# A change to a kernel

A Trainium2 kernel in raw Bass. Each change is traced through the code before it is run; then its result is given, and at the end why.

## The inputs

From the reference program:

~~~python
kernel_name = 'mk_lm_tower_d1_tok_ids256_r4_4ba8a2'
~~~

The reference program's inputs, by name, type and shape:

~~~text
x: int32 [4, 512]
fside_BS_continuous_positions: float32 [4, 512]
L0_tok_emb: float32 [64, 64]
L0_tok_locality_shapes: float32 [64, 4]
L0_tok_w1: float32 [128, 64, 7]
L0_tok_b1: float32 [128]
L0_tok_w2: float32 [64, 128, 5]
L0_tok_b2: float32 [64]
L0_tok_w3: float32 [1, 64, 3]
L0_tok_b3: float32 [1]
L0_tok_multiscale_widths: float32 [4]
L0_tok_scale_weights: float32 [4]
L0_attn_f_in_proj_w: float32 [256, 64]
L0_attn_f_in_proj_b: float32 [256]
L0_attn_f_x_proj_w: float32 [384, 128]
L0_attn_f_x_proj_b: float32 [384]
L0_attn_f_dt_bias: float32 [128]
L0_attn_f_A_log: float32 [128, 16]
L0_attn_f_D_skip: float32 [128]
L0_attn_f_out_proj_w: float32 [64, 128]
L0_attn_f_out_proj_b: float32 [64]
L0_attn_b_in_proj_w: float32 [256, 64]
L0_attn_b_in_proj_b: float32 [256]
L0_attn_b_x_proj_w: float32 [384, 128]
L0_attn_b_x_proj_b: float32 [384]
L0_attn_b_dt_bias: float32 [128]
L0_attn_b_A_log: float32 [128, 16]
L0_attn_b_D_skip: float32 [128]
L0_attn_b_out_proj_w: float32 [64, 128]
L0_attn_b_out_proj_b: float32 [64]
L0_attn_norm_w: float32 [64]
L0_attn_norm_b: float32 [64]
L0_attn_conv_w: float32 [64, 1, 3]
L0_attn_conv_b: float32 [64]
L0_ffn_attention_mask: float32 [8, 1, 1, 1024]
L0_ffn_wr: float32 [64, 1]
L0_ffn_br: float32 [1]
L0_ffn_w1: float32 [64, 256]
L0_ffn_b1: float32 [256]
L0_ffn_w2: float32 [256, 64]
L0_ffn_b2: float32 [64]
~~~

## The kernel

This version passes the check below. Parts that the changes do not touch are left out, as marked.

~~~python
from contextlib import ExitStack
import numpy as np
import concourse.bass as bass
from concourse import mybir
ALU = mybir.AluOpType
ACT = mybir.ActivationFunctionType
F32 = mybir.dt.float32
BF16 = mybir.dt.bfloat16
I32 = mybir.dt.int32
BATCH, SEQ, D = 4, 512, 64
VOCAB = 64
HID = 128
K1, K2, K3 = 7, 5, 3
KD = 3
SCALES = 4
ST = SEQ // 128
TILES = BATCH * ST
DI, HEADS, P_DIM, N_DIM = 128, 8, 16, 16
G = 4
PL = P_DIM // G
FF = 256
CAP = SEQ // 2 - 1
UNITS = 2 * BATCH
LN_EPS = 1e-5
ROUND = 1.5 * 2.0 ** 23
TWO_PI = 6.283185
RE = 6
RT = 6
RX = 5
EARLY = 18
SPLITS = 3
PAIRS = (K1 + 1) // 2
RC = 6
RD = 8
RS = 8
RH = 8
LEAD_DT, LEAD_DECAY, LEAD_DX = 3, 2, 2
LAG = 5
def columns(parts):
    at, out = 0, {}
    for name, n in parts:
        out[name] = (at, at + n)
        at += n
    return out, at
W128, W128_N = columns(
    [("tok_w1", PAIRS * HID), ("embloc", D + 4), ("tok_w2", K2 * D), ("tok_b1", 1), ("b3", 1), ("widths", SCALES), ("sw", SCALES), ("br", 1),
     ("ffn_w2", 2 * D), ("ffn_b1", 2)]
    + [(f"{d}_{n}", k) for d in "fb" for n, k in
       (("xp_dt", DI), ("xp_B", DI), ("xp_C", DI), ("in_bx", 1), ("in_bz", 1), ("xp_bdt", 1), ("dt_bias", 1),
        ("xp_bB", 1), ("xp_bC", 1), ("D_skip", 1), ("A_log", P_DIM), ("out_w", D))])
W64, W64_N = columns(
    [("w3", K3), ("b2", 1), ("norm_w", 1), ("norm_b", 1),
     ("conv_w", KD), ("conv_b", 1), ("ffn_w1", FF), ("wr", 128), ("ffn_b2", 1)]
    + [(f"{d}_{n}", k) for d in "fb" for n, k in (("in_wx", DI), ("in_wz", DI), ("out_b", 1))])
FIRST = PAIRS * HID + D + 4
C128, C128_N = columns(
    [("sel", PL * 128), ("ssum", PL * 32), ("tri", 128), ("place", TILES), ("eps", 1), ("one", 1), ("mean", D), ("centering", D),
     ("eye", D), ("vocab", 1)])
CG = 6
POST = 5
def make_plan():
    plan = {}
    def steps(v, u, s, *which):
        for k, n in which:
            at = (u + (s + k) // P_DIM, (s + k) % P_DIM) if 0 <= u < UNITS else (u, s + k)
            plan.setdefault(at, []).append((n, v))
    ln1 = ((0, "ln1_center"), (1, "ln1_square"), (2, "ln1_var"), (3, "ln1_rstd"), (4, "ln1_out"))
    front_in = ((0, "in_proj_x"), (1, "in_proj_z"))
    front = ((0, "silu"), (1, "x_proj_dt"), (2, "x_proj_B"), (2, "softplus_arg"), (3, "softplus_log"), (3, "x_proj_C"),
             (4, "C_out"), (3, "dt_log1p"), (3, "dt_out"), (4, "dtx_out"), (4, "dt_parts"), (5, "dtx_parts"))
    post_f = ((0, "gate"), (3, "out_proj"), (4, "ln2_square"), (5, "ln2_var"), (6, "ln2_rstd"), (7, "ln2_scale"),
              (10, "ln2_out"))
    post_b = ((0, "gate"), (3, "out_proj"), (4, "h2"), (7, "ln3_center"), (8, "ln3_square"), (9, "ln3_var"),
              (10, "ln3_rstd"), (10, "ln3_out"), (11, "residual"))
    ffn = ((0, "ffn_route"), (1, "ffn_route_copy"), (2, "ffn_col"), (3, "ffn_col_copy"), (4, "ffn_rank"),
           (7, "ffn_rank_sum"), (8, "ffn_mask"), (9, "ffn_up"), (10, "ffn_gelu"), (11, "ffn_down"), (12, "ffn_out"))
    last_ffn = ((0, "ffn_route"), (1, "ffn_route_copy"), (2, "ffn_col"), (3, "ffn_col_copy"), (4, "ffn_rank"),
                (6, "ffn_rank_sum"), (7, "ffn_mask"), (8, "ffn_up"), (9, "ffn_gelu"), (10, "ffn_down"), (11, "ffn_out"))
    last_post = ((0, "gate"), (1, "out_proj"), (2, "h2"), (3, "ln3_center"), (4, "ln3_square"), (5, "ln3_var"),
                 (6, "ln3_rstd"), (7, "ln3_out"), (8, "residual"))
    very_last_ffn = ((0, "ffn_route"), (1, "ffn_route_copy"), (2, "ffn_col"), (3, "ffn_col_copy"), (3, "ffn_up"),
                (3, "ffn_rank"), (4, "ffn_gelu"), (5, "ffn_rank_sum"), (6, "ffn_down"), (6, "ffn_mask"), (7, "ffn_out"))
    steps(0, -1, 0, *ln1)
    steps(0, -1, 5, *front_in)
    steps(0, -1, 7, *front)
    steps(1, -1, 11, *ln1)
    steps(1, -1, 16, *front_in)
    for v in range(UNITS):
        if v + 1 < UNITS:
            steps(v + 1, v, 0, *front)
        if v >= 1:
            steps(v - 1, v, POST, *(post_f if v - 1 < BATCH else post_b))
        if v + 2 < BATCH:
            steps(v + 2, v, 6, *ln1)
        if v < BATCH:
            steps(v, v, 11, (0, "conv"), (1, "conv_out"))
        if v == BATCH:
            steps(v, v, CG, (0, "conv_gelu"))
            for b in range(BATCH):
                steps(b, v + b, (CG + 3, 12, 5, 5)[b], (0, "conv_add"))
        if v - 2 >= BATCH:
            steps(v - 2, v, 3, *ffn)
        if v + 2 < UNITS:
            steps(v + 2, v, 14, *front_in)
    steps(UNITS - 2, UNITS, 0, *last_ffn)
    steps(UNITS - 1, UNITS, 0, *last_post)
    steps(UNITS - 1, UNITS, 9, *very_last_ffn)
    slots = [(-1, s) for s in range(EARLY)] + [(u, s) for u in range(UNITS) for s in range(P_DIM)]
    slots += [(UNITS, s) for s in range(32)]
    return plan, slots
PLAN, SLOTS = make_plan()
CORE_SLOTS = [slot for slot in SLOTS if slot[0] >= 0]
def run(kind, *tiles):
    return [(kind, t) for t in tiles]
TOKEN_ORDER = (
    run("hidden1", 0, 1) + run("amp_exponent", 0) + run("envelope", 0, 1) + run("hidden1", 2, 3) + run("wave", 0, 1)
    + run("envelope", 2, 3) + run("hidden2", 0, 1, 2, 3) + run("wave", 2, 3)
    + run("envelope", 4, 5) + run("wave", 4, 5) + run("context", 0)
    + run("envelope", 6, 7, 8) + run("wave", 6, 7, 8) + run("field_out", 0)
    + run("envelope", 9, 10) + run("slot", 1) + run("envelope", 11) + run("slot", 3)
    + run("wave", 9, 10, 11) + run("field_out", 1)
    + run("envelope", 12, 13) + run("wave", 12, 13) + run("envelope", 14, 15) + run("field_out", 2) + run("wave", 14, 15)
    + run("slot", *range(5, EARLY)) + run("field_out", 3))
SLOTS_PE = {5: range(0, 1), 7: range(1, 3), 8: range(3, 7), 13: range(7, 10), 14: range(10, 13), 15: range(13, EARLY)}
SLOTS_POOL = {8: range(0, 5), 14: range(5, EARLY)}
SLOTS_DVE = {15: range(0, EARLY)}
AMPS_AT = 6
def early(slots):
    return [step for s in slots for step in PLAN.get((-1, s), [])]
SHARED_FILLS = {"ln1_center": ["m1"], "ln1_var": ["v1"], "in_proj_x": ["xi"], "in_proj_z": ["z"], "x_proj_dt": ["dt"],
                "x_proj_B": ["B"],
                "x_proj_C": ["C"], "out_proj": ["o"], "ln2_var": ["v2"], "ln3_center": ["m3"], "ln3_var": ["v3"],
                "conv": ["cv"], "ffn_route": ["w"], "ffn_col": ["wc"], "ffn_rank_sum": ["rank"],
                "ffn_up": ["up0", "up1"], "ffn_down": ["y"]}
def number_fills():
    out, k = {}, 0
    for slot in SLOTS:
        for name, v in PLAN.get(slot, []):
            for product in SHARED_FILLS.get(name, []):
                out[product, v] = k
                k += 1
    return out
FILL = number_fills()
def build(nc, ids, w64, w128, pos, const, out):
    with ExitStack() as ctx:
        def sb(name, shape, dt=F32):
            return ctx.enter_context(nc.sbuf_tensor(name, shape, dt))
        def sem(name):
            return ctx.enter_context(nc.semaphore(name))
        bank = [ctx.enter_context(nc.psum_tensor(f"bank{i}", [128, 512], F32)) for i in range(8)]
        gathered, ctx_logit, conv_ps, field_ps = bank[0:3], bank[3], bank[4:8], bank[0:2]
        dt_rep, dx_rep, y_ps, shared = bank[0:2], bank[2:4], bank[4:6], bank[6:8]
        ids_sb = sb("ids_sb", [128, BATCH, SEQ], I32)
        w64_sb = sb("w64_sb", [64, W64_N])
        w128_sb = sb("w128_sb", [128, W128_N])
        const_sb = sb("const_sb", [128, C128_N])
        pos_sb = sb("pos_sb", [128, BATCH, SEQ])
        def w64c(name, k=None):
            a, b = W64[name]
            return w64_sb[:, a:b] if k is None else w64_sb[:, a + k:a + k + 1]
        def w128c(name, k=None):
            a, b = W128[name]
            return w128_sb[:, a:b] if k is None else w128_sb[:, a + k:a + k + 1]
        def constc(name):
            a, b = C128[name]
            return const_sb[:, a:b]
        tok_w2 = w128c("tok_w2").rearrange("c (k o) -> c k o", k=K2)
        sel = constc("sel").rearrange("r (l n) -> r l n", l=PL)
        ssum = constc("ssum").rearrange("r (l n) -> r l n", l=PL)
        mean64 = constc("mean")[0:D, :]
        centering = constc("centering")[0:D, :]
        hot = sb("hot", [128, BATCH, SEQ + K1 - 1], BF16)
        first = w128_sb[:, 0:FIRST]
        first_rest = sb("first_rest", [128, 2, FIRST])
        first_split = sb("first_split", [128, SPLITS, FIRST], BF16)
        loc = sb("loc", [128, TILES, D + 4])
        center = sb("center", [128, TILES])
        absw = sb("absw", [128, TILES])
        phase = sb("phase", [128, TILES])
        width = sb("width", [128, TILES, SCALES])
        inv_w = sb("inv_w", [128, TILES, SCALES])
        neg_half = sb("neg_half", [128, TILES, SCALES])
        amp_exp = sb("amp_exp", [128, TILES])
        amp_den = sb("amp_den", [128, TILES])
        amp_scale = sb("amp_scale", [128, TILES])
        sw2 = sb("sw2", [128, SCALES])
        scale_w = sb("scale_w", [128, TILES, SCALES])
        neg_b3 = sb("neg_b3", [128, 1])
        ctx_exp = sb("ctx_exp", [128, TILES])
        ctx_den = sb("ctx_den", [128, TILES])
        ctx_sig = sb("ctx_sig", [128, TILES])
        ctx_w = sb("ctx_w", [128, TILES, SCALES])
        amps = sb("amps", [128, TILES, SCALES, D])
        hid1 = sb("hid1", [HID, BATCH, SEQ + K2 - 1])
        hid2 = amps[0:D, :, :, :].rearrange("p j s e -> p (j s e)")[:, 0:BATCH * (SEQ + K3 - 1)].rearrange(
            "p (b t) -> p b t", b=BATCH)
        xd = sb("xd", [128, RX, SEQ])
        nearest = sb("nearest", [128, SCALES, SEQ])
        turn = sb("turn", [128, RT, SCALES, SEQ])
        env = sb("env", [128, RE, SCALES, SEQ])
        h1 = sb("h1", [D, BATCH, SEQ])
        xn = sb("xn", [D, BATCH, SEQ + 2])
        y1n = ids_sb[0:D, :, :].bitcast(F32)
        s_load = [sem(f"s_load{i}") for i in range(6)]
        s_hot = sem("s_hot")
        s_first = sem("s_first")
        s_firsthi = sem("s_firsthi")
        s_pad = sem("s_pad")
        s_gather = sem("s_gather")
        s_ampexp = sem("s_ampexp")
        s_param = sem("s_param")
        s_wgt = sem("s_wgt")
        s_conv1 = sem("s_conv1")
        s_hid1 = sem("s_hid1")
        s_conv2 = sem("s_conv2")
        s_hid2 = sem("s_hid2")
        s_conv3 = sem("s_conv3")
        s_negb3 = sem("s_negb3")
        s_ctxexp = sem("s_ctxexp")
        s_amps = sem("s_amps")
        s_xd = sem("s_xd")
        s_square = sem("s_square")
        s_turned = sem("s_turned")
        s_turn = sem("s_turn")
        s_env = sem("s_env")
        s_sin = sem("s_sin")
        s_wave = sem("s_wave")
        s_last_wave = sem("s_last_wave")
        s_field = sem("s_field")
        s_fielddone = sem("s_fielddone")
        s_h1 = sem("s_h1")
        s_dve = sem("s_dve")
        s_act = sem("s_act")
        s_fill = [sem("s_fill0"), sem("s_fill1")]
        s_evac = [sem("s_evac0"), sem("s_evac1")]
        def filled(eng, product, v):
            eng.wait_ge(s_fill[FILL[product, v] % 2], FILL[product, v] // 2 + 1)
        def evacuated(eng, product, v):
            eng.wait_ge(s_evac[FILL[product, v] % 2], FILL[product, v] // 2 + 1)
        names = ("rstd1 xn sp_arg sp_abs sp_parts dt dtx rest rest2 gate rstd2 sc2 y1n cgelu h1c rstd3 xn3 hx "
                 "rankbits out bias A sel diag outbc outwc").split()
        S = {n: sem("s_" + n) for n in names}
        s_stack = [sem(f"s_stack{g}") for g in range(G)]
        s_outdma = [sem("s_outdma0"), sem("s_outdma1")]
        s_dtrep = sem("s_dtrep")
        s_dxrep = sem("s_dxrep")
        s_decay = sem("s_decay")
        s_drive = sem("s_drive")
        s_state = sem("s_state")
        s_hc = sem("s_hc")
        s_ysum = sem("s_ysum")
        arena = [turn[:, i, :, :].rearrange("p s t -> p (s t)") for i in range(RT)]
        arena += [env[:, i, :, :].rearrange("p s t -> p (s t)") for i in range(RE)]
        def cut(i, rows=128):
            return arena[i][0:rows, :].rearrange("p (a t) -> p a t", t=SEQ)
        xi, sp2 = cut(RT + RE - 2)[:, 0:3], cut(RT + RE - 2)[:, 3:4]
        zs, gated = cut(RT + RE - 1)[:, 0:3], cut(RT + RE - 1)[:, 3:4]
        dt, dtx, rest = (cut(RT - 2)[:, i:i + n] for i, n in ((0, 1), (1, 1), (2, 2)))
        sp = cut(RT - 1)[:, 0:3]
        hot_f = hot[:, :, :].rearrange("p b t -> p (b t)").bitcast(F32)
        ln1_x, ln1_sq, ln1_r = hot_f[0:D, 0:SEQ], hot_f[0:D, SEQ:2 * SEQ], first_split[0:D, :, :].rearrange("p i n -> p (i n)").bitcast(F32)[:, 0:SEQ]
        Bt, Ct = hid1[:, 0:2, 0:SEQ], hid1[:, 2:4, 0:SEQ]
        rest2 = first_rest[:, :, 0:SEQ]
        stack = amps[:, :, :, :].rearrange("p j s e -> p (j s e)").rearrange("p (q g t) -> p q g t", q=2, g=G)
        stack_hi = amps[:, :, :, :].rearrange("p j s e -> p (j s e)").bitcast(BF16).rearrange(
            "p (q g t w) -> p q g t w", q=2, g=G, w=2)[:, :, :, :, 1]
        pool_ = [cut(i)[:, k, :] for i in (*range(RT - 2), *range(RT, RT + RE - 2)) for k in range(4)]
        hacc = cut(RT + RE - 3, D)
        pool_ = pool_[:-4]
        ln_a, ln_b = (cut(RT + RE - 4, D)[:, 2 * i:2 * i + 2] for i in range(2))
        pool_ = pool_[:-4] + [nearest[:, i, :] for i in range(4)] + [xd[:, i, :] for i in range(RX)]
        decay, drive, state, hc = ([pool_.pop(0) for _ in range(n)] for n in (RD, RC, RS, RH))
        wrow = pos_sb[:, 0:1, :]
        bits = [hot[:, t, 0:SEQ] for t in range(ST)]
        tie = sb("tie", [128, ST, 128], BF16)
        ones_bf = sb("ones_bf", [128, D], BF16)
        wcol = sb("wcol", [128, ST])
        ffh = pos_sb[:, 1:3, :]
        ffin = hacc[:, 0:2, :]
        mask = hacc[:, 2, :]
        sel_bf = sb("sel_bf", [128, PL, 128], BF16)
        out_wc = sb("out_wc", [128, D])
        out_wsum = sb("out_wsum", [128, 1])
        out_bc = sb("out_bc", [D, 1])
        diag = sb("diag", [D, KD, D])
        neg_A = sb("neg_A", [128, 2, P_DIM])
        dt_b = sb("dt_b", [128, 2])
        block = ctx.enter_context(nc.Block())
        @block.sync
        def _(sp_):
            sp_.dma_start(first, w128[:, 0:FIRST]).then_inc(s_load[5], 16)
            sp_.dma_start(const_sb[:, :], const).then_inc(s_load[3], 16)
            sp_.dma_start(ids_sb[:, :, :], ids).then_inc(s_load[0], 16)
            sp_.dma_start(w128_sb[:, FIRST:], w128[:, FIRST:]).then_inc(s_load[2], 16)
            sp_.dma_start(w64_sb[:, :], w64).then_inc(s_load[1], 16)
            sp_.dma_start(pos_sb[:, :, :], pos).then_inc(s_load[4], 16)
            sources = (cut(RT - 2)[:, 0:2], cut(RT - 2)[:, 2:4], rest2)
            sp_.wait_ge(s_field, TILES)
            for v in range(UNITS):
                sp_.wait_ge(S["rest2"], 2 * v + 2)
                for g in range(G):
                    if v >= 1:
                        sp_.wait_ge(s_dtrep, P_DIM * (v - 1) + PL * (g + 1))
                        sp_.wait_ge(s_dxrep, P_DIM * (v - 1) + PL * (g + 1))
                    for j, source in enumerate(sources):
                        sp_.dma_start(stack[32 * j:32 * j + 32, :, g, :], source[32 * g:32 * g + 32, :, :])\
                           .then_inc(s_stack[g], 16)
# ... lines 308 to 313 left out
        def _(pe):
# ... lines 315 to 325 left out
            def conv1(b):
                for k in range(PAIRS):
                    for i in range(SPLITS):
                        last = mm(conv_ps[b][:, :], first_split[:, i, k * HID:(k + 1) * HID], hot[:, b, 2 * k:2 * k + SEQ],
                                  start=k == 0 and i == 0, stop=k == PAIRS - 1 and i == SPLITS - 1)
                last.then_inc(s_conv1, 1)
            def conv2(b):
                pe.wait_ge(s_hid1, b + 1)
                for k in range(K2):
                    last = mm(conv_ps[b][0:D, :], tok_w2[:, k, :], hid1[:, b, k:k + SEQ], start=k == 0, stop=k == K2 - 1)
                last.then_inc(s_conv2, 1)
            def conv3(b):
                if b == 0:
                    pe.wait_ge(s_load[1], 16)
                    pe.wait_ge(s_load[3], 16)
                    mm(ctx_logit[0:D, TILES:TILES + 1], centering, w64c("f_out_b"), start=True, stop=True)
                pe.wait_ge(s_hid2, b + 1)
                for t in range(ST):
                    for k in range(K3):
                        last = mm(ctx_logit[:, b * ST + t:b * ST + t + 1],
                                  hid2[:, b, t * 128 + k:t * 128 + k + 128], w64c("w3", k),
                                  start=k == 0, stop=k == K3 - 1)
                last.then_inc(s_conv3, 1)
# ... lines 349 to 351 left out
            def fill(product, v, rows, pairs):
                k = FILL[product, v]
                if k >= 2:
                    pe.wait_ge(s_evac[k % 2], k // 2)
                for i, (lhsT, rhs) in enumerate(pairs):
                    last = mm(shared[k % 2][0:rows, 0:rhs.shape[-1]], lhsT, rhs, start=i == 0, stop=i == len(pairs) - 1)
                last.then_inc(s_fill[k % 2], 1)
            def small(name, v):
                d, b = divmod(v, BATCH)
                D_ = "fb"[d]
# ... lines 362 to 397 left out
                elif name == "ln3_var":
                    evacuated(pe, "m3", v)
                    fill("v3", v, D, [(mean64, ln_b[:, 0, :])])
                elif name == "ffn_route":
                    pe.wait_ge(S["xn3"], b + 1)
                    fill("w", v, 128, [(w64c("wr"), xn[:, b, 1:SEQ + 1])])
                elif name == "ffn_col":
                    evacuated(pe, "w", v)
                    k = FILL["wc", v]
# ... lines 407 to 409 left out
                    last.then_inc(s_fill[k % 2], 1)
                elif name == "ffn_rank_sum":
                    pe.wait_ge(S["rankbits"], b + 1)
                    k = FILL["rank", v]
# ... lines 414 to 418 left out
                    last.then_inc(s_fill[k % 2], 1)
                elif name == "ffn_up":
                    for i in range(2):
                        fill(f"up{i}", v, 128, [(w64c("ffn_w1")[:, i * 128:(i + 1) * 128], xn[:, b, 1:SEQ + 1])])
                elif name == "ffn_down":
                    evacuated(pe, "up0", v)
                    evacuated(pe, "up1", v)
                    w2 = w128c("ffn_w2")
                    fill("y", v, D, [(w2[:, i * D:(i + 1) * D], ffh[:, i, :]) for i in range(2)])
            def replicate(q, c):
                v, p = divmod(c, P_DIM)
                g, l = divmod(p, PL)
                rep, made, used = ((dt_rep, s_dtrep, s_decay), (dx_rep, s_dxrep, s_drive))[q]
                if l == 0:
                    pe.wait_ge(s_stack[g], 16 * SPLITS * (v + 1))
                    if v == 0:
                        pe.wait_ge(S["sel"], g + 2)
                if c >= 2:
                    pe.wait_ge(used, c - 1)
                mm(rep[c % 2][:, :], sel_bf[:, l, :], stack_hi[:, q, g, :], start=True, stop=True).then_inc(made, 1)
            def sum_n(c):
                v, p = divmod(c, P_DIM)
                g, l = divmod(p, PL)
                if p == 0 and v >= 2:
                    pe.wait_ge(S["gate"], v - 1)
                pe.wait_ge(s_hc, c + 1)
                mm(y_ps[v % 2][32 * g:32 * g + 32, :], ssum[:, l, :], hc[c % RH], start=l == 0, stop=l == PL - 1,
                   tile_position=(0, 32 * g)).then_inc(s_ysum, 1)
# ... lines 447 to 463 left out
            for u, s in CORE_SLOTS:
                for name, v in PLAN.get((u, s), []):
                    small(name, v)
                if 0 <= u < UNITS:
                    c = u * P_DIM + s
                    if c == 0:
                        for k in range(LEAD_DT):
                            replicate(0, k)
                            if k < LEAD_DX:
                                replicate(1, k)
                    if c + LEAD_DT < UNITS * P_DIM:
                        replicate(0, c + LEAD_DT)
                    if c + LEAD_DX < UNITS * P_DIM:
                        replicate(1, c + LEAD_DX)
                    if c >= LAG:
                        sum_n(c - LAG)
                    if c == UNITS * P_DIM - 1:
                        for k in range(c - LAG + 1, c + 1):
                            sum_n(k)
        @block.vector
        def _(ve):
            v_ = nc.vector
            chain = [0]
            def link(ins):
                chain[0] += 1
                ins.then_inc(s_dve, 1)
                ve.wait_ge(s_dve, chain[0])
# ... lines 491 to 519 left out
            def over_scales(a):
                return a.unsqueeze(2).to_broadcast([128, TILES, SCALES])
            def over_tiles(a):
                return a.unsqueeze(1).to_broadcast([128, TILES, SCALES])
# ... lines 524 to 559 left out
            def read(product, v):
                k = FILL[product, v]
                filled(ve, product, v)
                return shared[k % 2], s_evac[k % 2]
            def small(name, v):
                d, b = divmod(v, BATCH)
                D_ = "fb"[d]
# ... lines 567 to 595 left out
                elif name == "h2":
                    ps, ev = read("o", v)
                    ve.wait_ge(S["h1c"], b + 1)
                    v_.scalar_tensor_tensor(h1[:, b, :], ps[0:D, ::-1], w64c("b_out_b"), h1[:, b, :], ALU.add, ALU.add)\
                        .then_inc(ev, 1)
                elif name == "ln3_out":
                    ve.wait_ge(S["rstd3"], b + 1)
                    v_.tensor_tensor(xn[:, b, 1:SEQ + 1], ln_a[:, 1, :], ln_b[:, 1, :], ALU.mult).then_inc(S["xn3"], 1)
                elif name == "ffn_col_copy":
                    ps, ev = read("wc", v)
                    v_.tensor_copy(wcol[:, :], ps[:, 0:ST]).then_inc(ev, 1)
                elif name == "ffn_mask":
                    ps, ev = read("rank", v)
                    ve.wait_ge(S["h1c"], 3)
                    v_.scalar_tensor_tensor(mask[:, :], ps[0:D, :], CAP - 0.5, wrow[0:D, 0, :], ALU.is_lt, ALU.mult).then_inc(ev, 1)
                elif name == "ffn_rank":
                    evacuated(ve, "w", v)
                    evacuated(ve, "wc", v)
# ... lines 614 to 620 left out
                    last.then_inc(S["rankbits"], 1)
                elif name == "ffn_out":
                    ps, ev = read("y", v)
                    if b >= 2:
# ... lines 625 to 628 left out
            def drive_step(c):
                v = c // P_DIM
                if c % P_DIM == 0:
                    evacuated(ve, "B", v)
                ve.wait_ge(s_dxrep, c + 1)
                v_.tensor_tensor(drive[c % RC], dx_rep[c % 2][:, :], Bt[:, v % 2, :], ALU.mult).then_inc(s_drive, 1)
            def scan_step(c):
                ve.wait_ge(s_decay, c + 1)
                ve.wait_ge(s_drive, c + 1)
                if c >= RS:
                    ve.wait_ge(s_hc, c - RS + 1)
                v_.tensor_tensor_scan(state[c % RS], decay[c % RD], drive[c % RC], 0.0,
                                      ALU.mult, ALU.add).then_inc(s_state, 1)
            ve.wait_ge(s_load[4], 16)
            def distance(j):
                if j >= RX:
                    ve.wait_ge(s_env, j - RX + 1)
                v_.tensor_scalar(xd[:, j % RX, :], pos_sb[:, j // ST, :], center[:, j:j + 1], None, ALU.subtract).then_inc(s_xd, 1)
# ... lines 647 to 681 left out
            for u, s in CORE_SLOTS:
                for name, v in PLAN.get((u, s), []):
                    small(name, v)
                if 0 <= u < UNITS:
                    c = u * P_DIM + s
                    if c == 0:
                        for k in range(LEAD_DX):
                            drive_step(k)
                    if c + LEAD_DX < UNITS * P_DIM:
                        drive_step(c + LEAD_DX)
                    scan_step(c)
        @block.scalar
        def _(ac):
            act = nc.scalar.activation
            chain = [0]
            def link(ins):
                chain[0] += 1
                ins.then_inc(s_act, 1)
                ac.wait_ge(s_act, chain[0])
# ... lines 701 to 703 left out
            def hidden1(b):
                ac.wait_ge(s_conv1, b + 1)
                act(hid1[:, b, 2:2 + SEQ], conv_ps[b][:, :], ACT.Gelu, bias=w128c("tok_b1")).then_inc(s_hid1, 1)
            def hidden2(b):
                ac.wait_ge(s_conv2, b + 1)
                act(hid2[:, b, 1:1 + SEQ], conv_ps[b][0:D, :], ACT.Gelu, bias=w64c("b2")).then_inc(s_hid2, 1)
            def envelope(j):
                ac.wait_ge(s_square, j + 1)
                if j >= RE:
                    ac.wait_ge(s_field, j - RE + 1)
                for s in range(SCALES):
                    last = act(env[:, j % RE, s, :], xd[:, j % RX, :], ACT.Exp, scale=neg_half[:, j, s:s + 1])
                last.then_inc(s_env, 1)
            def wave(j):
                ac.wait_ge(s_turn, j + 1)
                act(turn[:, j % RT, :, :], turn[:, j % RT, :, :], ACT.Sin, scale=TWO_PI).then_inc(s_sin, 1)
            def field_out(b):
                ac.wait_ge(s_field, ST * (b + 1))
                act(h1[:, b, :], field_ps[b % 2][0:D, :], ACT.Copy).then_inc(s_h1, 1)
            def read(product, v):
                k = FILL[product, v]
                filled(ac, product, v)
                return shared[k % 2], s_evac[k % 2]
            def rstd(product, v, out_):
                ps, ev = read(product, v)
                act(out_, ps[0:D, :], ACT.Ln, bias=constc("eps")[0:D, :]).then_inc(ev, 1)
                evacuated(ac, product, v)
            def small(name, v):
                d, b = divmod(v, BATCH)
                D_ = "fb"[d]
# ... lines 734 to 788 left out
                elif name == "ln3_square":
# ... lines 790 to 793 left out
                    act(ln_b[:, 0, :], ps[0:D, :], ACT.Square).then_inc(ev, 1)
                elif name == "ln3_rstd":
                    if b:
                        ac.wait_ge(S["xn3"], b)
                    rstd("v3", v, ln_b[:, 1, :])
                    act(ln_b[:, 1, :], ln_b[:, 1, :], ACT.Exp, scale=-0.5).then_inc(S["rstd3"], 1)
                elif name == "ffn_route_copy":
                    ps, ev = read("w", v)
                    if b:
                        evacuated(ac, "rank", v - 1)
                    act(wrow[:, 0, :], ps[:, :], ACT.Identity, bias=w128c("br")).then_inc(ev, 1)
                elif name == "conv_gelu":
                    evacuated(ac, "cv", BATCH - 1)
                    act(hacc[:, :, :], hacc[:, :, :], ACT.Gelu, bias=w64c("conv_b")).then_inc(S["cgelu"], 1)
                    nc.scalar.preload_act_table_set("natural_log_exp_and_others")
                elif name == "ffn_gelu":
                    if b:
                        filled(ac, "y", v - 1)
# ... lines 812 to 815 left out
            def decay_step(c):
                d, p = c // P_DIM // BATCH, c % P_DIM
                ac.wait_ge(s_dtrep, c + 1)
                if c >= RD:
                    ac.wait_ge(s_state, c - RD + 1)
                act(decay[c % RD][:, 1:], dt_rep[c % 2][:, 1:], ACT.Exp, scale=neg_A[:, d, p:p + 1]).then_inc(s_decay, 1)
            def context(_):
                ac.wait_ge(s_conv3, BATCH)
                ac.wait_ge(s_negb3, 1)
                act(ctx_exp[:, :], ctx_logit[:, 0:TILES], ACT.Exp, bias=neg_b3[:, :], scale=-1.0).then_inc(s_ctxexp, 1)
                act(out_bc[:, :], ctx_logit[0:D, TILES:TILES + 1], ACT.Copy).then_inc(S["outbc"], 1)
                for d in range(2):
                    last = act(neg_A[:, d, :], w128c("fb"[d] + "_A_log"), ACT.Exp)
                link(last)
                link(act(neg_A[:, :, :], neg_A[:, :, :], ACT.Copy, scale=-1.0))
            def amp_exponent(_):
                ac.wait_ge(s_param, 1)
                act(amp_exp[:, :], loc[:, :, D + 2], ACT.Exp, scale=-1.0).then_inc(s_ampexp, 1)
            def slot(s):
                for name, v in early([s]):
                    small(name, v)
# ... lines 837 to 843 left out
            for u, s in CORE_SLOTS:
                for name, v in PLAN.get((u, s), []):
                    small(name, v)
                if 0 <= u < UNITS:
                    c = u * P_DIM + s
                    if c == 0:
                        for k in range(LEAD_DECAY):
                            decay_step(k)
                    if c + LEAD_DECAY < UNITS * P_DIM:
                        decay_step(c + LEAD_DECAY)
        @block.gpsimd
        def _(po):
            tt = nc.gpsimd.tensor_tensor
            def small(name, v):
# ... lines 858 to 869 left out
                elif name == "conv_add":
                    po.wait_ge(S["cgelu"], 1)
                    tt(h1[:, v, :], h1[:, v, :], hacc[:, v, :], ALU.add).then_inc(S["h1c"], 1)
                elif name == "residual":
                    po.wait_ge(S["xn3"], b + 1)
                    tt(h1[:, b, :], h1[:, b, :], xn[:, b, 1:SEQ + 1], ALU.add).then_inc(S["hx"], 1)
                elif name == "ffn_out":
                    evacuated(po, "y", v)
                    po.wait_ge(S["hx"], b + 1)
                    tt(ffin[:, b % 2, :], ffin[:, b % 2, :], h1[:, b, :], ALU.add).then_inc(S["out"], 1)
            def read_out(c):
                v = c // P_DIM
                if c % P_DIM == 0:
                    evacuated(po, "C", v)
                po.wait_ge(s_state, c + 1)
                if c >= RH:
                    po.wait_ge(s_ysum, c - RH + 1)
                tt(hc[c % RH], state[c % RS], Ct[:, v % 2, :], ALU.mult).then_inc(s_hc, 1)
# ... lines 888 to 893 left out
            for u, s in CORE_SLOTS:
                for name, v in PLAN.get((u, s), []):
                    small(name, v)
                if 0 <= u < UNITS:
                    read_out(u * P_DIM + s)
def constants():
# ... lines 900 to 909 left out
    c["place"] = np.tile(line.reshape(ST, 128).T, (1, BATCH))
# ... lines 911 to 920 left out
def kernel(**inputs):
# ... lines 922 to 925 left out
    def row(a, p=128):
        return np.broadcast_to(a.reshape(1, -1), (p, a.size))
# ... lines 928 to 959 left out
    def side_by_side(parts, places):
        return np.ascontiguousarray(np.concatenate([parts[n] for n in places], 1))
# ... lines 962 to 968 left out
    args = [nc.dram_tensor(n, a.shape, mybir.dt.from_np(a.dtype), kind="ExternalInput").ap() for n, a in arrays.items()]
    out = nc.dram_tensor("out", (D, BATCH, SEQ), F32, kind="ExternalOutput").ap()
# ... lines 971 to 974 left out
~~~

## The check

Each version is built for the chip and then run in the instruction-level simulator with its race detector on. The run must end, and the outputs must be finite and agree with the reference within bounds. A version can fail by a data race, a semaphore race, a deadlock, NaN or inf, wrong values, a read of memory that it has not written, or a refusal by the build. The simulator fills memory that was never written with NaN and refuses most reads of bytes that still belong to an earlier tile.

## Change 1, to the kernel above

~~~diff
--- before.py
+++ after.py
@@ -74,12 +74,12 @@
               (10, "ln3_rstd"), (10, "ln3_out"), (11, "residual"))
     ffn = ((0, "ffn_route"), (1, "ffn_route_copy"), (2, "ffn_col"), (3, "ffn_col_copy"), (4, "ffn_rank"),
            (7, "ffn_rank_sum"), (8, "ffn_mask"), (9, "ffn_up"), (10, "ffn_gelu"), (11, "ffn_down"), (12, "ffn_out"))
-    last_ffn = ((0, "ffn_route"), (1, "ffn_route_copy"), (2, "ffn_col"), (3, "ffn_col_copy"), (4, "ffn_rank"),
-                (6, "ffn_rank_sum"), (7, "ffn_mask"), (8, "ffn_up"), (9, "ffn_gelu"), (10, "ffn_down"), (11, "ffn_out"))
     last_post = ((0, "gate"), (1, "out_proj"), (2, "h2"), (3, "ln3_center"), (4, "ln3_square"), (5, "ln3_var"),
-                 (6, "ln3_rstd"), (7, "ln3_out"), (8, "residual"))
-    very_last_ffn = ((0, "ffn_route"), (1, "ffn_route_copy"), (2, "ffn_col"), (3, "ffn_col_copy"), (3, "ffn_up"),
-                (3, "ffn_rank"), (4, "ffn_gelu"), (5, "ffn_rank_sum"), (6, "ffn_down"), (6, "ffn_mask"), (7, "ffn_out"))
+                 (6, "ln3_rstd"), (7, "ln3_out"), (8, "residual"), (9, "ffn_route"), (10, "ffn_route_copy"),
+                 (11, "ffn_col"), (12, "ffn_col_copy"), (12, "ffn_rank"), (14, "ffn_up"), (14, "ffn_gelu"),
+                 (16, "ffn_rank_sum"), (16, "ffn_mask"), (17, "ffn_down"), (18, "ffn_out"))
+    ffn_before = ((0, "ffn_route"), (1, "ffn_route_copy"), (2, "ffn_col"), (3, "ffn_col_copy"), (4, "ffn_rank"),
+                  (6, "ffn_rank_sum"), (7, "ffn_mask"), (12, "ffn_up"), (13, "ffn_gelu"), (15, "ffn_down"), (16, "ffn_out"))
     steps(0, -1, 0, *ln1)
     steps(0, -1, 5, *front_in)
     steps(0, -1, 7, *front)
@@ -102,9 +102,8 @@
             steps(v - 2, v, 3, *ffn)
         if v + 2 < UNITS:
             steps(v + 2, v, 14, *front_in)
-    steps(UNITS - 2, UNITS, 0, *last_ffn)
     steps(UNITS - 1, UNITS, 0, *last_post)
-    steps(UNITS - 1, UNITS, 9, *very_last_ffn)
+    steps(UNITS - 2, UNITS, 0, *ffn_before)
     slots = [(-1, s) for s in range(EARLY)] + [(u, s) for u in range(UNITS) for s in range(P_DIM)]
     slots += [(UNITS, s) for s in range(32)]
     return plan, slots
~~~

### Trace

1. Hunks in order.
- Hunk 1 removes `last_ffn` and `very_last_ffn`. It extends `last_post` with the feed-forward steps of the last unit at offsets 9 to 18, and adds `ffn_before`, where `ffn_up`, `ffn_gelu`, `ffn_down` and `ffn_out` sit at 12, 13, 15 and 16. Touched through the plan: the fills w, wc, rank, up0, up1, y in `shared` (banks 6 and 7), `s_fill`, `s_evac`, `ffh`, `mask`, `wrow`, `bits`, `wcol`, `ffin`.
- Hunk 2 schedules `last_post` for v=7 first, then `ffn_before` for v=6. In a shared slot v=7 steps now precede v=6 steps.

2. Merged plan for u=8. Since u equals `UNITS`, `steps` keeps `(u, s + k)` unwrapped. The `residual` of v=6 comes from `post_b` at s=5+11=16, so it lands at (8,0).
- 0: gate 7, ffn_route 6. 1: out_proj 7, ffn_route_copy 6. 2: h2 7, ffn_col 6. 3: ln3_center 7, ffn_col_copy 6. 4: ln3_square 7, ffn_rank 6.
- 5: ln3_var 7. 6: ln3_rstd 7, ffn_rank_sum 6. 7: ln3_out 7, ffn_mask 6. 8: residual 7.
- 9: ffn_route 7. 10: ffn_route_copy 7. 11: ffn_col 7. 12: ffn_col_copy 7, ffn_rank 7, ffn_up 6. 13: ffn_gelu 6.
- 14: ffn_up 7, ffn_gelu 7. 15: ffn_down 6. 16: ffn_rank_sum 7, ffn_mask 7, ffn_out 6. 17: ffn_down 7. 18: ffn_out 7.
The last slot, 18, is below 32, so nothing is dropped.

3. Fill numbers. The total is m1 4, v1 4, xi/z/dt/B/C 5×8=40, o 8, v2 4, m3 4, v3 4, cv 4, and six products for each of four feed-forwards, 24. That makes 96, numbered 0 to 95. The u=8 part has 15 fills, so it starts at 81:
w6=81, o7=82, wc6=83, m3_7=84, v3_7=85, rank6=86, w7=87, wc7=88, up0_6=89, up1_6=90, up0_7=91, up1_7=92, y6=93, rank7=94, y7=95.
The numbering follows `PLAN` order and TensorE issues in the same order, so numbering and issue agree.

4. First part of the tail on TensorE: is each `pe.wait_ge(s_evac[k % 2], k // 2)` satisfiable? Fill k needs fill k-2 evacuated. Fill 83 needs w6 (81), evacuated by ScalarE in ffn_route_copy 6 at slot 1. Fill 86 needs m3_7 (84), whose consumer belongs to ln3_center or ln3_square, early in the tail. Fill 87 needs v3_7 (85), evacuated by `rstd` on ScalarE at slot 6, before anything later there. Fill 88 needs rank6 (86), evacuated by VectorE in ffn_mask 6 at slot 7.
At slot 7 VectorE now meets ln3_out 7 first, which waits for `S["rstd3"]`. That depends on fill 85, which TensorE issues before 86, so there is no circle there.

5. `wrow`: ffn_route_copy 7 at slot 10 overwrites it. Could ffn_mask 6 still be reading? The code has `if b: evacuated(ac, "rank", v - 1)`, and rank6 is evacuated by the very `scalar_tensor_tensor` that reads `wrow`. That closes it. `bits` and `wcol`: ffn_rank 7 waits for `evacuated(ve, "w", v)`, and w7 is evacuated only after rank6 is, so ffn_rank_sum 6 has already finished with `bits`.

6. Slots 12 and 13. up0_6 (89) needs w7 (87) evacuated by ScalarE at slot 10. up1_6 (90) needs wc7 (88) evacuated by VectorE through ffn_col_copy 7 at slot 12, which waits only for fill 88, already issued at slot 11. Both pass. ScalarE then runs ffn_gelu 6: `filled(ac, "y", v - 1)` asks for y5, which unit 7 issued long before. It consumes 89 and 90, and writes `ffh`.

7. Slot 14 on TensorE. up0_7 (91) needs 89 evacuated and up1_7 (92) needs 90; ffn_gelu 6 supplies both. TensorE moves on to slot 15, ffn_down 6.
`evacuated(pe, "up0", v)` and `evacuated(pe, "up1", v)` for v=6 pass. Then `fill("y", 6, ...)` has k=93 and executes `pe.wait_ge(s_evac[1], 46)`.
Which increments make up 46? The odd fills 1, 3, ..., 91 are exactly 46. Without fill 91 the count stops at 45, as every fill gives its parity one increment. So y6 cannot start until up0_7 has been evacuated.

8. Who evacuates up0_7? ffn_up is consumed by ffn_gelu, on ScalarE. Its body opens with:
`if b: filled(ac, "y", v - 1)`
For v=7, b=3, so it waits for y6: `s_fill[93 % 2] >= 93 // 2 + 1`, that is `s_fill[1] >= 47`. Odd fills through 91 provide 46 increments; the 47th comes from the last matmul of y6.
Lines 812 to 815, the rest of this branch, are left out, but they follow the printed wait, so any evacuation in them comes after it in ScalarE's instruction stream.

9. Can another party break the circle? TensorE stands at y6 waiting for `s_evac[1]` to reach 46, which needs ScalarE past its wait. ScalarE stands waiting for `s_fill[1]` to reach 47, which needs TensorE past y6. Fill 95, the only other odd fill left, comes after 93 on TensorE. VectorE's outstanding work is ffn_mask 7 (fill 94) and ffn_out 6 (y6 itself), both behind 93. The Trainium skill describes ScalarE as strict FIFO and lets TensorE pull forward only weight loads, never matmuls, so no reordering frees it. The wait is permanent on every schedule.

10. How did the removed order avoid it? It issued ffn_down 6 at slot 10 and ffn_up 7 at slot 12, so y6's fill came before up0_7. Its y6 then needed only the evacuation of up1_6 or an earlier fill, and ffn_gelu 7's wait for y6 was met in time. The new order puts ffn_up 7 between ffn_up 6 and ffn_down 6.

11. Remaining places.
- `ffh`: gelu 7 would overwrite before ffn_down 6 had read, but the printed wait for y6 stops that; this is the guard that now closes the circle.
- `mask`: at slot 16 VectorE has ffn_mask 7 ahead of ffn_out 6. If lines 625 to 628, which are left out, read `mask`, batch 2 would use batch 3's mask. VectorE reaches ffn_mask 7 only after fill 94, behind the blocked 93, so this is never met.
- ffn_rank 7 on VectorE at slot 12 needs only w7 and wc7, and completes.
- The `sync` queue's part for the outputs is left out; it cannot supply `s_fill` for y6.

12. Weighing. The circle between the fill of y6 (93) on TensorE and ffn_gelu 7 on ScalarE is certain and is met before the possible mask overwrite. Accesses ahead of it stay ordered by the waits in steps 4 to 6. The forecast is a deadlock in the tail.

Verdict before the run: it deadlocks (chance of passing: 2 in 100).

### Result

The version deadlocked.

~~~text
DeadlockException: Deadlock detected!
simulate(): machine quiescent with 13 timeline(s) still parked — deadlock:
  Core 0: PE waits for ACT, ACT waits for PE.
  Core 0: PE is stuck at I-1654 (Matmult, kernel.py:356): s_evac1 (Sem138) is 45 and must be >= 46. ACT I-3868 (Activation, kernel.py:813) would add 1, but comes 2 instructions after I-3867, where ACT is stuck; 2 more instructions would add to it.
  Core 0: ACT is stuck at I-3867 (EventSemaphore, just before kernel.py:813): s_fill1 (Sem136) is 46 and must be >= 47. PE I-1655 (Matmult, kernel.py:356) would add 1, but comes 1 instruction after I-1654, where PE is stuck; 1 more instruction would add to it.
  Core 0: PL is stuck at I-4398 (EventSemaphore, just before kernel.py:878): s_evac1 (Sem138) is 45 and must be >= 47. DVE I-3023 (TensorScalarPtr, kernel.py:626) would add 1, but comes 3 instructions after I-3018, where DVE is stuck; 2 more instructions would add to it.
  Core 0: SP is stuck at I-224 (DMACopy, kernel.py:309): s_out (Sem158) is 2 and must be >= 3. PL I-4399 (TensorTensor, kernel.py:878) would add 1, but comes 1 instruction after I-4398, where PL is stuck; 1 more instruction would add to it.
  Core 0: DVE is stuck at I-3018 (EventSemaphore, just before kernel.py:609): s_fill0 (Sem135) is 47 and must be >= 48. PE I-1665 (Matmult, kernel.py:416) would add 1, but comes 10 instructions after I-1654, where PE is stuck.
~~~

## Trying a fix

Steps 7 and 8 found it: PE's `s_evac1` wait, 45 against 46, is y6 needing up0_7 evacuated; ACT's `s_fill1` wait, 46 against 47, is `ffn_gelu` 7 needing y6. Offset 15 for `ffn_down` set it off; y6 must precede up0_7, and `ffn_out` 6 must precede `ffn_mask` 7.

~~~diff
--- before.py
+++ after.py
@@ -80,5 +80,5 @@
                  (16, "ffn_rank_sum"), (16, "ffn_mask"), (17, "ffn_down"), (18, "ffn_out"))
     ffn_before = ((0, "ffn_route"), (1, "ffn_route_copy"), (2, "ffn_col"), (3, "ffn_col_copy"), (4, "ffn_rank"),
-                  (6, "ffn_rank_sum"), (7, "ffn_mask"), (12, "ffn_up"), (13, "ffn_gelu"), (15, "ffn_down"), (16, "ffn_out"))
+                  (6, "ffn_rank_sum"), (7, "ffn_mask"), (12, "ffn_up"), (13, "ffn_gelu"), (13, "ffn_down"), (14, "ffn_out"))
     steps(0, -1, 0, *ln1)
     steps(0, -1, 5, *front_in)
~~~

y6 becomes fill 91, up0_7 92 and up1_7 93. y6 needs only up0_6 evacuated, so `ffn_gelu` 7 gets its wait. The new dependence is that 93 needs y6 evacuated by `ffn_out` 6, which VectorE now meets at slot 14, before `ffn_mask` 7 at 16. That also keeps the `mask` of batch 2. Fills 94 and 95 then need only `ffn_gelu` 7. Left-out waits in `ffn_out` remain a small risk. Chance of passing: 93 in 100.

The patched version passed the check.

The run confirms that y6 ahead of up0_7 ends the circle; the patched version was not run on a chip. The patch cures the fault, giving up the later `ffn_down` 6 and `ffn_out` 6. The forecast's "needs only up0_6 evacuated" is false: `ffn_down` also waits for up1_6. "Fills 94 and 95 then need only `ffn_gelu` 7" omits `S["rankbits"]`, for which `ffn_rank_sum` 7 waits before fill 94.

## Why change 1 failed

The rule comes from the code: each engine runs its stream in order, so the y fill that `ffn_gelu` waits for must not need an evacuation made later in that same gelu. Before the change y6 was issued at slot 10 and ffn_up 7 at slot 12.

A chip would hang too (not run): both waits are unsatisfiable, and the skill pages keep matmuls in program order and ScalarE strict FIFO.

The trace in hindsight. The forecast was right, by the real cause, and steps 7 and 8 decided it. Step 9's list of VectorE work omits ffn_out 7, which changes nothing. Steps 6 and 7 relied on left-out lines for the gelu's evacuations; the message places one on ScalarE. Step 11's doubt about `mask` rests on left-out lines and stays open for the failing version, which stops first. The patched version has ffn_out 6 at slot 14, before ffn_mask 7 at 16. There the printed waits require that order as well: up1_7 needs y6 evacuated, and the rank fill is issued after up1_7.

To carry over. When a plan change interleaves two units' steps over two shared PSUM banks, renumber the fills and check, for each fill k, that the evacuation of fill k-2 does not sit behind a wait for fill k or for a later fill, such as the guard on the previous unit's `ffn_down`.
